# A change to a kernel

A Trainium2 kernel in raw Bass. Each change is traced through the code before it is run; then its result is given, and at the end why.

## The inputs

From the reference program:

~~~python
kernel_name = 'mk_conv_attn_hybrid_d2_conv_nchw128_1196d4'
~~~

The reference program's inputs, by name, type and shape:

~~~text
x: float32 [4, 128, 64, 64]
L0_conv_w_reduce: float32 [32, 128]
L0_conv_b_reduce: float32 [32]
L0_conv_w_span: float32 [392, 32]
L0_conv_b_span: float32 [392]
L1_attn_w_qkv: float32 [384, 128]
L1_attn_w_proj: float32 [128, 128]
L1_attn_b_proj: float32 [128]
L1_ffn_sigma: float32 [16]
L1_ffn_phi: float32 [4096, 16]
L1_ffn_M_u: float32 [4, 3, 128, 128]
L1_ffn_M_phi_plus: float32 [4, 16, 128, 128]
L1_ffn_M_phi_minus: float32 [4, 16, 128, 128]
L1_ffn_log_weights: float32 [4]
L1_ffn_gumbel: float32 [4]
~~~

## The kernel

This version passes the check below. Parts that the changes do not touch are left out, as marked.

~~~python
from contextlib import ExitStack
import concourse.bass as bass
from concourse import mybir
F32 = mybir.dt.float32
F16 = mybir.dt.float16
ALU = mybir.AluOpType
ACT = mybir.ActivationFunctionType
AX = mybir.AxisListType
P = 128
B = 4
IMG = 64
T = IMG * IMG
CH = 512
NCH = T // CH
ROWS = CH // IMG
KS = 7
DIL = 2
PAD = 6
GC = 8
CG = P // GC
CR = 32
TAPS = KS * KS
PW = IMG + 2 * PAD
POOL_TAPS = 4
PE_TAPS = KS - POOL_TAPS
PROD_ROWS = 4
# ... lines 27 to 33 left out
HD = P // HEADS
WIN = 64
NW = CH // WIN
NPAIR = NW // 2
NEG = -10000.0
NK = 16
NE = 4
AR = 3
HALF = T // 2
NBLK = HALF // P
NGRP = HALF // CH
PH_SCALE = 4096.0
# ... lines 46 to 57 stand in the diff
            return on.enter_context(nc.sbuf_tensor(name, shape, dt))
        def ps(name, shape, on):
            return on.enter_context(nc.psum_tensor(name, shape, F32))
# ... lines 61 to 73 stand in the diff
        st0 = ExitStack()
        with st0:
            flip = sb("flip", [P, P], on=st0)
            wq_raw = sb("wq_raw", [P, 3, P], on=st0)
            wp_raw = sb("wp_raw", [P, P], on=st0)
            gate_in = sb("gate_in", [P, 2, NE], on=st0)
            gate_t = sb("gate_t", [P, 8, NE], on=st0)
            gate_s = sb("gate_s", [P, 8], on=st0)
            sig_in = sb("sig_in", [P, 3, NK], on=st0)
# ... lines 83 to 91 stand in the diff
            weights_in = sem("weights_in")
            gate_ld = sem("gate_ld")
            phi_ld = sem("phi_ld")
            consts = sem("consts")
            ident0 = sem("ident0")
            wT_ready = sem("wT_ready")
            phi_rowmax = sem("phi_rowmax")
            phi_maxT = sem("phi_maxT")
            phi_max = sem("phi_max")
            phi_bc = sem("phi_bc")
            phi_scaled = sem("phi_scaled")
            phi_T = sem("phi_T")
            line_part = sem("line_part")
# ... lines 105 to 110 stand in the diff
            expd = sem("expd")
            sigd = sem("sigd")
            with nc.Block() as block:
                @block.sync
                def _(sp):
                    sp.dma_start(phi_in[:], phi.rearrange("(a l) k -> a l k", a=P)).then_inc(phi_ld, 16)
                    sp.dma_start(wq_raw[:], w_qkv.rearrange("(t p) c -> p t c", p=P)).then_inc(weights_in, 16)
                    sp.dma_start(wp_raw[:], w_proj).then_inc(weights_in, 16)
                    sp.dma_start(gate_in[:, 0], bass.AP(log_weights.tensor, 0, [[0, P], [1, NE]])).then_inc(gate_ld, 16)
# ... lines 120 to 127 stand in the diff
                    sp.wait_ge(gate_ld, 48)
                @block.gpsimd
                def _(pool):
                    nc.gpsimd.memset(ident[:], 0.0).then_inc(ident0, 1)
                    nc.gpsimd.memset(gn_avg[:], 1.0 / GN_CH).then_inc(ident0, 1)
                    nc.gpsimd.memset(flip[:], 0.0).then_inc(ident0, 1)
                    pool.wait_ge(ident0, 3)
                    nc.gpsimd.affine_select(out=ident[:], in_=ident[:], compare_op=ALU.not_equal, fill=1.0,
# ... lines 136 to 138 left out
                    gv = gn_avg[:].rearrange("p (g r) -> p g r", r=GN_CH)
# ... lines 140 to 145 left out
                                            channel_multiplier=-1).then_inc(consts, 1)
                    nc.gpsimd.memset(averager[:], 1.0 / P).then_inc(consts, 1)
                    nc.gpsimd.memset(one_row[:], 1.0).then_inc(consts, 1)
                    nc.gpsimd.memset(eps_col[:], LN_EPS).then_inc(consts, 1)
                    nc.gpsimd.memset(line32[:, :, HALF:], 0.0).then_inc(consts, 1)
                    nc.gpsimd.memset(line_sb[:, :, :, HALF:], 0.0).then_inc(consts, 1)
# ... lines 152 to 158 stand in the diff
                    pe.wait_ge(weights_in, 48)
                    for t in range(3):
                        nc.tensor.transpose(psA[:, t], wq_raw[:, t], ident[:])
                    nc.tensor.transpose(psA[:, 3], wp_raw[:], ident[:]).then_inc(wT_ready, 1)
                    pe.wait_ge(phi_rowmax, 1)
                    nc.tensor.transpose(psB[0:1, :], phi_m[:, 0:1], ident[:]).then_inc(phi_maxT, 1)
                    pe.wait_ge(phi_max, 1)
                    nc.tensor.matmul(psB[:, 0:1], one_row[:], phi_m[0:1, 1:2], start=True, stop=True).then_inc(phi_bc, 1)
                    pe.wait_ge(phi_scaled, 1)
                    for r in range(8):
                        if r >= 4:
                            pe.wait_ge(line_part, r - 3)
                        for j in range(4):
                            slot = (1 - j // 2) * 2 + j % 2
                            last = nc.tensor.matmul(psP[0:NK, r % 4, slot * P:(slot + 1) * P], phi_n[:, 4 * r + j],
                                                    flip[:], start=True, stop=True)
                        last.then_inc(phi_T, 1)
                @block.scalar
                def _(act):
# ... lines 178 to 184 left out
                    for r in range(8):
                        act.wait_ge(phi_T, r + 1)
                        for q in range(2):
                            src = psP[0:NK, r % 4, :].rearrange("p (j q a) -> p q j a", q=2, j=2)[:, q]
                            dst = line32[:, q, 0:HALF].rearrange("p (a l) -> p l a", l=16)[:, 14 - 2 * r:16 - 2 * r]
                            last = nc.scalar.activation(dst, src, ACT.Copy)
# ... lines 191 to 198 stand in the diff
                    def link(ins):
                        n[0] += 1
                        ins.then_inc(v0, 1)
                        dve.wait_ge(v0, n[0])
                    dve.wait_ge(gate_ld, 48)
                    link(nc.vector.tensor_tensor(gate_t[:, 0], gate_in[:, 0], gate_in[:, 1], ALU.add))
                    link(nc.vector.tensor_reduce(gate_s[:, 0:1], gate_t[:, 0], AX.X, ALU.max))
                    link(nc.vector.tensor_scalar(gate_t[:, 1], gate_t[:, 0], gate_s[:, 0:1], None, ALU.subtract))
                    link(nc.vector.memset(gate_s[:, 4:5], 1.0))
                    dve.wait_ge(expd, 1)
                    link(nc.vector.tensor_reduce(gate_s[:, 1:2], gate_t[:, 2], AX.X, ALU.add))
                    link(nc.vector.reciprocal(gate_s[:, 2:3], gate_s[:, 1:2]))
                    link(nc.vector.tensor_scalar(gate_t[:, 3], gate_t[:, 2], gate_s[:, 2:3], None, ALU.mult))
                    link(nc.vector.tensor_reduce(gate_s[:, 3:4], gate_t[:, 3], AX.X, ALU.max))
                    link(nc.vector.tensor_scalar(gate_t[:, 4], gate_t[:, 3], gate_s[:, 3:4], None, ALU.is_equal))
                    for i in range(NE):
                        link(nc.vector.tensor_tensor(gate_t[:, 5, i:i + 1], gate_t[:, 4, i:i + 1], gate_s[:, 4:5], ALU.mult))
                        link(nc.vector.tensor_tensor(gate_s[:, 4:5], gate_s[:, 4:5], gate_t[:, 5, i:i + 1], ALU.subtract))
                    link(nc.vector.tensor_tensor(gate_t[:, 6], gate_t[:, 5], gate_t[:, 3], ALU.subtract))
                    link(nc.vector.tensor_tensor(gate[:], gate_t[:, 6], gate_t[:, 3], ALU.add))
# ... lines 219 to 222 left out
                    nc.vector.tensor_reduce(phi_m[0:1, 1:2], psB[0:1, :], AX.X, ALU.max).then_inc(phi_max, 1)
# ... lines 224 to 226 left out
                    nc.vector.tensor_scalar(phi_n[:], phi_in[:], phi_m[:, 3:4], PH_SCALE, ALU.mult,
                                            ALU.mult).then_inc(phi_scaled, 1)
                    link(nc.vector.tensor_scalar(phi_m[:, 4:5], phi_m[:, 2:3], 1.0 / (PH_SCALE * U_SCALE), None, ALU.mult))
                    dve.wait_ge(sigd, 2)
                    for i in range(NE):
                        link(nc.vector.tensor_scalar(mix[:, i], sig_in[:, 2], gate[:, i:i + 1], phi_m[:, 4:5],
# ... lines 233 to 242 stand in the diff
                    link(nc.vector.tensor_copy(wprojT[:], psA[:, 3]))
        st1 = ExitStack()
        with st1:
            xpad = sb("xpad", [P, PW, PW], on=st1)
            red = sb("red", [KROWS, T], F16, on=st1)
            tapw = sb("tapw", [KROWS, TAPS, P], F16, on=st1)
            ws_raw = sb("ws_raw", [98, 4, 3, CR], on=st1)
            ws32 = sb("ws32", [KROWS, GC * TAPS], on=st1)
            ws_hi = sb("ws_hi", [KROWS, GC * TAPS], F16, on=st1)
            ws16 = sb("ws16", [KROWS, GC * TAPS], F16, on=st1)
# ... lines 253 to 302 left out
            with nc.Block() as block:
                @block.sync
                def _(sp):
                    for b in range(B):
                        sp.dma_start(X[:, b], x_v[:, b]).then_inc(x_in, 16)
                    for n in range(3):
                        sp.dma_start(wr_raw[n * CR:(n + 1) * CR], w_reduce).then_inc(cw_in, 16)
                        sp.dma_start(bred[n * CR:(n + 1) * CR, 0:1], b_reduce.rearrange("(c a) -> c a", a=1)).then_inc(cw_in, 16)
                        sp.dma_start(ws_raw[:, :, n], w_span.rearrange("(t r) o -> r t o", r=98)).then_inc(cw_in, 16)
                    sp.dma_start(ws32[3 * CR:KROWS, :], bass.AP(b_span.tensor, 0, [[0, 2], [1, GC * TAPS]])).then_inc(cw_in, 16)
                @block.gpsimd
                def _(pool):
# ... lines 315 to 324 left out
                    pool.sem_inc(pool_added, ADDS)
                    for b in range(B):
                        with pool.Fori(0, NCH, 1) as c:
                            g = b * NCH + c
                            for i in range(1, KS):
# ... lines 330 to 334 left out
                                nc.gpsimd.tensor_tensor(sums[:], prod[:, 0] if i == 1 else sums[:], prod[:, i % PROD_ROWS],
                                                        ALU.add).then_inc(pool_added, 1)
                @block.tensor
                def _(pe):
                    pe.sem_inc(summed, SUMMED)
                    pe.wait_ge(cw_in, 160)
                    for t in range(4):
                        last = nc.tensor.transpose(taps_ps[0:3 * CR, 0, t * 98:(t + 1) * 98],
# ... lines 343 to 397 left out
                def _(act):
# ... lines 399 to 515 left out
        XN = sb("XN", [P, B, 2 + T], on=stN)
# ... lines 517 to 608 left out
        with st2:
# ... lines 610 to 657 left out
            with nc.Block() as block:
# ... lines 659 to 685 left out
                def _(pe):
                    pe.sem_inc(v_mm, 1)
                    with pe.Fori(0, NG2, 1) as i:
# ... lines 689 to 717 left out
                        def heads(s):
# ... lines 719 to 721 left out
                            for a in range(2):
                                for n in range(NPAIR):
                                    last = nc.tensor.transpose(psV[:, a, n * P:(n + 1) * P],
# ... lines 725 to 727 left out
                            for n in range(NPAIR):
                                for w in range(2):
                                    for a in range(2):
                                        hp = slice(a * 2 * HD, (a + 1) * 2 * HD)
                                        tok = slice((2 * n + w) * WIN, (2 * n + w + 1) * WIN)
                                        last = nc.tensor.matmul(psO[hp, 1, tok], vs[:, s, 2 * n + w, hp],
# ... lines 734 to 747 left out
                def _(act):
                    act.sem_inc(pt_out, 1)
                    act.wait_ge(v_zero, 1)
                    with act.Fori(0, NG2, 1) as i:
                        g = i * 2
                        for s in range(2):
# ... lines 754 to 756 left out
                            for j in range(2):
                                half = slice(j * WIN, (j + 1) * WIN)
                                dst = vs[half, s].rearrange("p w (a j c) -> p (w a) j c", a=2, j=2)[:, :, j]
                                src = psV[half].rearrange("p b (w a j c) -> p (b w a) j c", a=2, j=2, c=HD)[:, :, j]
                                last = nc.scalar.activation(dst, src, ACT.Copy)
# ... lines 762 to 771 left out
                def _(dve):
# ... lines 773 to 775 left out
                    for b in range(B):
                        with dve.Fori(0, NCH // 2, 1) as i:
# ... lines 778 to 784 left out
                            def mask(s):
                                dve.wait_ge(s_mm, g + s + 1)
                                src = psS[:, :, s * NPAIR * WIN:(s + 1) * NPAIR * WIN].rearrange("p h (n k) -> p h n k", k=WIN)
# ... lines 788 to 790 left out
                            def shift(s):
# ... lines 792 to 796 left out
                            def normalise(s):
                                dve.wait_ge(exped, g + s + 1)
                                nc.vector.tensor_reduce(red1[:, s, 1], rows[s], AX.X, ALU.add).then_inc(sumd, 1)
# ... lines 800 to 802 left out
                                nc.vector.tensor_tensor(rows[s], rows[s], spread_row(red1[:, s, 2]),
                                                        ALU.mult).then_inc(probs, 1)
# ... lines 805 to 812 left out
                            for s in range(2):
                                dve.wait_ge(y_mm, g + s + 1)
                                xv = X[:, b, bass.ts(i * 2 + s, CH)]
                                nc.vector.scalar_tensor_tensor(out=xv, in0=psO[:, 0], scalar=bproj[:], in1=xv,
                                                               op0=ALU.add, op1=ALU.add).then_inc(y_out, 1)
        layer_norm("ln2")
        U = shared[:].bitcast(F16).rearrange("p (b q n h c) -> p b q n h c", b=B, q=2, n=NBLK, h=2)
        SEGS = []
        for A in range(NGRP):
# ... lines 822 to 824 left out
        with st3:
# ... lines 826 to 837 left out
            with nc.Block() as block:
                @block.sync
                def _(sp):
                    sp.dma_start(mu[:], m_u.rearrange("i a d e -> d i a e")).then_inc(mu_in, 16)
                    sp.wait_ge(mu_in, 16)
                @block.tensor
                def _(pe):
                    pe.wait_ge(mu_ready, NE)
                    for b in range(B):
                        for t in range(AG):
                            par, A = t // NGRP, t % NGRP
                            pe.wait_ge(ar_out, b * AG + (t - 2 if t >= 3 else 0))
                            for si, (c0, c1, ne) in enumerate(SEGS[A]):
                                for a in range(AR):
                                    lo = 2 + 2 * (A * CH + c0) + par - a
                                    last = nc.tensor.matmul(psA[:, t % 3, c0:c1], mu[:, ne - 1, a],
                                                            XN[:, b, lo:lo + 2 * (c1 - c0) - 1:2],
                                                            start=(a == 0), stop=(a == AR - 1))
                            last.then_inc(ar_mm, 1)
                            for r in (2 * t, 2 * t + 1) if UG == 2 * AG else (t,):
                                pe.wait_ge(u_lo, b * UG + (r - 2 if r >= 3 else 0))
                                for j in range(4):
                                    rp, rb = (4 * r + j) // NBLK, (4 * r + j) % NBLK
                                    first = 2 + rp + 2 * P * rb
                                    last = nc.tensor.transpose(psU[:, r % 3, j], XN[:, b, first:first + 2 * P - 1:2], ident[:])
                                last.then_inc(ut_mm, 1)
                @block.scalar
                def _(act):
# ... lines 866 to 872 left out
                def _(dve):
                    dve.wait_ge(mu_in, 16)
                    nc.vector.tensor_scalar(mu[:, 0], mu[:, 0], gate[:, 0:1], None, ALU.mult).then_inc(mu_ready, 1)
                    for e in range(1, NE):
                        dve.wait_ge(mu_ready, e)
                        nc.vector.scalar_tensor_tensor(out=mu[:, e], in0=mu[:, e], scalar=gate[:, e:e + 1],
                                                       in1=mu[:, e - 1], op0=ALU.mult, op1=ALU.add).then_inc(mu_ready, 1)
                    for b in range(B):
                        for t in range(AG):
                            par, A = t // NGRP, t % NGRP
                            dve.wait_ge(ar_mm, b * AG + t + 1)
                            lo = 2 * A * CH + par
                            xv = X[:, b, lo:lo + 2 * CH - 1:2]
                            nc.vector.tensor_tensor(xv, psA[:, t % 3], xv, ALU.add).then_inc(ar_out, 1)
                            for r in (2 * t, 2 * t + 1) if UG == 2 * AG else (t,):
                                rp, rb = 4 * r // NBLK, 4 * r % NBLK
                                dve.wait_ge(u_hi, b * UG + r + 1)
                                nc.vector.scalar_tensor_tensor(out=U[:, b, rp, rb:rb + 4, 1], in0=psU[:, r % 3],
                                                               scalar=U_SCALE, in1=U[:, b, rp, rb:rb + 4, 0],
                                                               op0=ALU.mult, op1=ALU.subtract).then_inc(u_lo, 1)
# ... lines 893 to 906 stand in the diff
            m_in = sem("m_in")
            v_step = sem("v_step")
            v_step_pool = sem("v_step_pool")
            v_ready = sem("v_ready")
            v_ready_pool = sem("v_ready_pool")
            mk_ready = sem("mk_ready")
            msum_ready = sem("msum_ready")
            mt_step = sem("mt_step")
            c_mm = sem("c_mm")
            w_mm = sem("w_mm")
# ... lines 917 to 1105 stand in the diff
def kernel(**inputs):
    import numpy as np
    import concourse.bacc as bacc
    from concourse.bass_utils import run_bass_kernel_spmd
    nc = bacc.Bacc("TRN2", target_bir_lowering=False, num_devices=1)
    arrays, args = {}, []
    for name in _INS:
        a = np.ascontiguousarray(inputs[name])
        arrays[f"in_{name}"] = a
        args.append(nc.dram_tensor(f"in_{name}", a.shape, mybir.dt.from_np(a.dtype), kind="ExternalInput").ap())
    out = nc.dram_tensor("out_x", inputs["x"].shape, F32, kind="ExternalOutput").ap()
# ... lines 1117 to 1119 left out
~~~

## The check

Each version is built for the chip and then run in the instruction-level simulator with its race detector on. The run must end, and the outputs must be finite and agree with the reference within bounds. A version can fail by a data race, a semaphore race, a deadlock, NaN or inf, wrong values, a read of memory that it has not written, or a refusal by the build. The simulator fills memory that was never written with NaN and refuses most reads of bytes that still belong to an earlier tile.

## Change 1, to the kernel above

~~~diff
--- before.py
+++ after.py
@@ -46,12 +46,16 @@
 U_SCALE = 256.0
 HC = CH // 2
 LINE = P + HALF
-SW = HALF + 1
+F_FROM = HALF - 2 * CH - HC
+G_FROM = F_FROM - HC
+F_W = HALF + 1 - F_FROM
+G_W = HALF + P - CH + 1 - G_FROM
+H_W = HALF + P - 2 * CH + 1
 def program(nc, x, w_reduce, b_reduce, w_span, b_span, w_qkv, w_proj, b_proj,
             sigma, phi, m_u, m_plus, m_minus, log_weights, gumbel, out):
     x_v = x.rearrange("b c h w -> c b (h w)")
     out_v = out.rearrange("b c h w -> c b (h w)")
-    lines = nc.dram_tensor("filter_lines", [NK, 2, 4, LINE], F16, kind="Internal").ap()
+    lines = nc.dram_tensor("filter_lines", [NK, 2, 8, LINE], F16, kind="Internal").ap()
     top = ExitStack()
     with top:
         def sb(name, shape, dt=F32, on=top):
@@ -61,13 +65,14 @@
         def sem(name):
             return top.enter_context(nc.semaphore(name))
         X = sb("X", [P, B, T])
-        ident = sb("ident", [P, P])
-        averager = sb("averager", [P, P])
-        gn_avg = sb("gn_avg", [P, P])
+        weights = sb("weights", [P, 8, P])
+        ident = weights[:, 0]
+        averager = weights[:, 1]
+        gn_avg = weights[:, 2]
         eps_col = sb("eps_col", [P, 1])
-        one_row = sb("one_row", [1, P])
-        wqkvT = sb("wqkvT", [P, 3, P])
-        wprojT = sb("wprojT", [P, P])
+        one_row = weights[0:1, 7]
+        wqkvT = weights[:, 3:6]
+        wprojT = weights[:, 6]
         bproj = sb("bproj", [P, 1])
         mix = sb("mix", [P, NE, NK])
         gate = sb("gate", [P, NE])
@@ -83,9 +88,12 @@
             phi_in = sb("phi_in", [P, 32, NK], on=st0)
             phi_n = sb("phi_n", [P, 32, NK], on=st0)
             phi_m = sb("phi_m", [P, 6], on=st0)
-            line32 = sb("line32", [NK, 2, HALF + HC], on=st0)
-            sum32 = sb("sum32", [NK, 2, HALF], on=st0)
-            line_sb = sb("line_sb", [NK, 2, 4, LINE], F16, on=st0)
+            line32 = sb("line32", [NK, 2, HALF + HC + CH], on=st0)
+            scratch = X[0:NK].rearrange("p b t -> p (b t)").rearrange("p (q z) -> p q z", q=2)
+            g32 = scratch[:, :, 0:HALF]
+            h32 = scratch[:, :, HALF:2 * HALF + HC]
+            k32 = scratch[:, :, 2 * HALF + HC:3 * HALF + HC]
+            line_sb = sb("line_sb", [NK, 2, 8, LINE], F16, on=st0)
             psA = ps("psA", [P, 4, P], st0)
             psB = ps("psB", [P, P], st0)
             psP = ps("psP", [P, 4, CH], st0)
@@ -105,6 +113,7 @@
             line_sum = sem("line_sum")
             line_hi = sem("line_hi")
             line_lo = sem("line_lo")
+            line_lo_pool = sem("line_lo_pool")
             line_zero = sem("line_zero")
             lines_out = sem("lines_out")
             v0 = sem("v0")
@@ -120,8 +129,9 @@
                     sp.dma_start(gate_in[:, 1], bass.AP(gumbel.tensor, 0, [[0, P], [1, NE]])).then_inc(gate_ld, 16)
                     sp.dma_start(sig_in[:, 0], bass.AP(sigma.tensor, 0, [[0, P], [1, NK]])).then_inc(gate_ld, 16)
                     sp.dma_start(bproj[:], b_proj.rearrange("(c a) -> c a", a=1)).then_inc(weights_in, 16)
-                    sp.wait_ge(line_hi, 2)
+                    sp.wait_ge(line_hi, 4)
                     sp.wait_ge(line_lo, 2)
+                    sp.wait_ge(line_lo_pool, 2)
                     sp.dma_start(lines, line_sb[:]).then_inc(lines_out, 16)
                     sp.wait_ge(lines_out, 16)
                     sp.wait_ge(weights_in, 48)
@@ -152,7 +162,12 @@
                     pool.wait_ge(consts, 8)
                     pool.wait_ge(line_hi, 1)
                     nc.gpsimd.tensor_tensor(line_sb[:, :, 1, 0:HALF], line32[:, :, 0:HALF], line_sb[:, :, 0, 0:HALF],
-                                            ALU.subtract).then_inc(line_lo, 1)
+                                            ALU.subtract).then_inc(line_lo_pool, 1)
+                    pool.wait_ge(line_sum, 2)
+                    pool.wait_ge(line_hi, 3)
+                    pool.wait_ge(line_lo_pool, 1)
+                    nc.gpsimd.tensor_tensor(line_sb[:, :, 5, 0:HALF], h32[:, :, 0:HALF], line_sb[:, :, 4, 0:HALF],
+                                            ALU.subtract).then_inc(line_lo_pool, 1)
                 @block.tensor
                 def _(pe):
                     pe.wait_ge(consts, 8)
@@ -191,8 +206,9 @@
                         last.then_inc(line_part, 1)
                     act.wait_ge(line_part, 8)
                     nc.scalar.activation(line_sb[:, :, 0, 0:HALF], line32[:, :, 0:HALF], ACT.Copy).then_inc(line_hi, 1)
-                    act.wait_ge(line_sum, 1)
-                    nc.scalar.activation(line_sb[:, :, 2, 0:HALF], sum32[:], ACT.Copy).then_inc(line_hi, 1)
+                    for n, src in enumerate((g32, h32[:, :, 0:HALF], k32)):
+                        act.wait_ge(line_sum, n + 1)
+                        nc.scalar.activation(line_sb[:, :, 2 * n + 2, 0:HALF], src, ACT.Copy).then_inc(line_hi, 1)
                 @block.vector
                 def _(dve):
                     n = [0]
@@ -233,10 +249,17 @@
                                                      ALU.mult, ALU.mult))
                     dve.wait_ge(consts, 8)
                     dve.wait_ge(line_part, 8)
-                    nc.vector.tensor_tensor(sum32[:], line32[:, :, 0:HALF], line32[:, :, HC:HC + HALF], ALU.add).then_inc(line_sum, 1)
-                    dve.wait_ge(line_sum, 1)
+                    nc.vector.tensor_tensor(g32, line32[:, :, 0:HALF], line32[:, :, HC:HC + HALF], ALU.add).then_inc(line_sum, 1)
+                    nc.vector.tensor_tensor(h32, line32[:, :, 0:HALF + HC], line32[:, :, CH:CH + HALF + HC],
+                                            ALU.add).then_inc(line_sum, 1)
+                    dve.wait_ge(line_sum, 2)
+                    nc.vector.tensor_tensor(k32, h32[:, :, 0:HALF], h32[:, :, HC:HC + HALF], ALU.add).then_inc(line_sum, 1)
                     dve.wait_ge(line_hi, 2)
-                    nc.vector.tensor_tensor(line_sb[:, :, 3, 0:HALF], sum32[:], line_sb[:, :, 2, 0:HALF],
+                    nc.vector.tensor_tensor(line_sb[:, :, 3, 0:HALF], g32, line_sb[:, :, 2, 0:HALF],
+                                            ALU.subtract).then_inc(line_lo, 1)
+                    dve.wait_ge(line_sum, 3)
+                    dve.wait_ge(line_hi, 4)
+                    nc.vector.tensor_tensor(line_sb[:, :, 7, 0:HALF], k32, line_sb[:, :, 6, 0:HALF],
                                             ALU.subtract).then_inc(line_lo, 1)
                     dve.wait_ge(wT_ready, 1)
                     nc.vector.tensor_copy(wqkvT[:], psA[:, 0:3])
@@ -893,14 +916,20 @@
         stN.close()
         st4 = ExitStack()
         with st4:
-            S = sb("S", [P, 2, 4, SW], F16, on=st4)
-            V = sb("V", [P, B, 2, NGRP - 1, 2, 2, P], F16, on=st4)
+            SF = sb("SF", [P, 2, 2, F_W], F16, on=st4)
+            SG = sb("SG", [P, 2, 2, G_W], F16, on=st4)
+            SH = sb("SH", [P, 2, 4, H_W], F16, on=st4)
+            HB = HC // P
+            V = sb("V", [P, 2, 2, 6 * HB, 2, P], F16, on=st4)
+            VD_AT = 3 * HB
+            D_AT = 4 * HB
             m_raw = sb("m_raw", [P, 2, NE, P], on=st4)
             mt = sb("mt", [P, 2, NE, P], on=st4)
             mk = sb("mk", [P, NE], on=st4)
-            conv_sb = sb("conv_sb", [P, NGRP, CH], on=st4)
-            w_sb = sb("w_sb", [P, 2, HC], on=st4)
-            psC = ps("psC", [P, NGRP, CH], st4)
+            conv_sb = sb("conv_sb", [P, 2, CH], on=st4)
+            w_sb = weights[:, 0:4].rearrange("p (s a) c -> p s (a c)", s=2)
+            d_sb = weights[:, 4:8].rearrange("p a c -> p (a c)")
+            psC = ps("psC", [P, 4, CH], st4)
             psW = ps("psW", [P, 2, CH], st4)
             psY = ps("psY", [P, 2, CH], st4)
             f_in = [sem("f_in0"), sem("f_in1")]
@@ -917,189 +946,257 @@
             w_out = sem("w_out")
             c_out_act = sem("c_out_act")
             c_out_dve = sem("c_out_dve")
+            d_used = sem("d_used")
             m_mm = sem("m_mm")
             y_added = sem("y_added")
             stored = sem("stored")
-            ITEMS = B * 2 * NGRP
-            FIRSTS = ITEMS // NGRP
-            LATER = ITEMS - FIRSTS
+            PASSES = B // 2
+            GROUPS = 4
+            KINDS = 5
+            CHUNK = (0, 1, None, 2, 3)
+            BANK = (0, 1, 2, 3, 1)
+            UNITS = GROUPS * KINDS
+            WS = GROUPS * (KINDS - 1)
+            MIX = GROUPS * NGRP
+            AHEAD = 3
+            UNIT = [(n // (2 * KINDS), n // KINDS % 2, n % KINDS) for n in range(UNITS)]
+            MIXED = [n for n in range(UNITS) if CHUNK[n % KINDS] is not None]
             V_TMP = (NGRP - 1) * HC
-            ITEM = [(n // (2 * NGRP), n // NGRP % 2, n % NGRP) for n in range(ITEMS)]
-            def later(n):
-                return n // NGRP * (NGRP - 1) + max(n % NGRP - 1, 0)
-            def v_pieces(eng, ops, batches, tmp, step, ready):
-                t = tmp.rearrange("p (g i c) -> p g i c", g=NGRP - 1, i=2)
-                n = 0
-                for b in batches:
-                    for par in range(2):
-                        u = U[:, b, par, 0:NBLK - 4].rearrange("p (g a i) h c -> p a h g i c", a=2, i=2)
-                        v = V[:, b, par].rearrange("p g i h c -> p h g i c")
-                        ops.tensor_tensor(t, u[:, 0, 0], u[:, 1, 0], ALU.subtract).then_inc(step, 1)
-                        eng.wait_ge(step, n + 1)
-                        ops.tensor_tensor(t, t, u[:, 0, 1], ALU.add).then_inc(step, 1)
-                        eng.wait_ge(step, n + 2)
-                        ops.tensor_tensor(t, t, u[:, 1, 1], ALU.subtract).then_inc(step, 1)
-                        eng.wait_ge(step, n + 3)
-                        ops.tensor_copy(v[:, 0], t).then_inc(step, 1)
-                        eng.wait_ge(step, n + 4)
-                        ops.tensor_tensor(v[:, 1], t, v[:, 0], ALU.subtract).then_inc(step, 1)
-                        n += 5
+            def w_no(n):
+                return n // KINDS * (KINDS - 1) + max(n % KINDS - 1, 0)
+            def differences(eng, ops, b, slot, tmp, step, ready, done):
+                n = done
+                for par in range(2):
+                    u = U[:, b, par]
+                    v = V[:, slot, par].rearrange("p n h c -> p h n c")
+                    pairs = u[:, 0:NBLK - 4].rearrange("p (g a i) h c -> p a h g i c", a=2, i=HB)
+                    chunks = u[:, 0:8].rearrange("p (a n) h c -> p a h n c", a=2)
+                    half = tmp[:, 0:V_TMP].rearrange("p (g i c) -> p g i c", g=NGRP - 1, i=HB)
+                    whole = tmp[:, 0:CH].rearrange("p (n c) -> p n c", c=P)
+                    both = tmp[:, CH:CH + HC].rearrange("p (n c) -> p n c", c=P)
+                    v_half = v[:, :, 0:VD_AT].rearrange("p h (g i) c -> p h g i c", i=HB)
+                    for out, in0, in1, op in (
+                            (half, pairs[:, 0, 0], pairs[:, 1, 0], ALU.subtract),
+                            (half, half, pairs[:, 0, 1], ALU.add),
+                            (half, half, pairs[:, 1, 1], ALU.subtract),
+                            (v_half[:, 0], half, None, None),
+                            (v_half[:, 1], half, v_half[:, 0], ALU.subtract),
+                            (whole, chunks[:, 0, 0], chunks[:, 1, 0], ALU.subtract),
+                            (whole, whole, chunks[:, 0, 1], ALU.add),
+                            (whole, whole, chunks[:, 1, 1], ALU.subtract),
+                            (v[:, 0, D_AT:], whole, None, None),
+                            (v[:, 1, D_AT:], whole, v[:, 0, D_AT:], ALU.subtract),
+                            (both, whole[:, 0:HB], whole[:, HB:], ALU.subtract),
+                            (v[:, 0, VD_AT:D_AT], both, None, None),
+                            (v[:, 1, VD_AT:D_AT], both, v[:, 0, VD_AT:D_AT], ALU.subtract)):
+                        if in1 is None:
+                            last = ops.tensor_copy(out, in0)
+                        else:
+                            last = ops.tensor_tensor(out, in0, in1, op)
+                        n += 1
+                        last.then_inc(step, 1)
                         eng.wait_ge(step, n)
                 eng.sem_inc(ready, 1)
+            STEPS = 2 * 13
             with nc.Block() as block:
                 @block.gpsimd
                 def _(pool):
-                    def load_lines(q, at):
-                        pool.dma_start(S[:, q], bass.AP(lines.tensor, at, [[1, P], [LINE, 4], [1, SW]])).then_inc(f_in[q], 16)
-                    def load_matrices(at):
+                    def load_lines(q, k):
+                        at = (2 * k + q) * (8 * LINE)
+                        pool.dma_start(SF[:, q], bass.AP(lines.tensor, at + F_FROM, [[1, P], [LINE, 2], [1, F_W]])).then_inc(f_in[q], 16)
+                        pool.dma_start(SG[:, q], bass.AP(lines.tensor, at + 2 * LINE + G_FROM, [[1, P], [LINE, 2], [1, G_W]])).then_inc(f_in[q], 16)
+                        pool.dma_start(SH[:, q], bass.AP(lines.tensor, at + 4 * LINE, [[1, P], [LINE, 4], [1, H_W]])).then_inc(f_in[q], 16)
+                    def load_matrices(k):
                         for sign, m in enumerate((m_plus, m_minus)):
-                            pool.dma_start(m_raw[:, sign], bass.AP(m.tensor, at, [[P, P], [NK * P * P, NE], [1, P]])).then_inc(m_in, 16)
+                            pool.dma_start(m_raw[:, sign], bass.AP(m.tensor, k * (P * P), [[P, P], [NK * P * P, NE], [1, P]])).then_inc(m_in, 16)
+                    def reload(done, k):
+                        pool.wait_ge(c_mm, (2 * done - 1) * UNITS)
+                        load_lines(0, k)
+                        pool.wait_ge(msum_ready, 2 * done)
+                        load_matrices(k)
+                        pool.wait_ge(c_mm, 2 * done * UNITS)
+                        load_lines(1, k)
                     load_lines(0, 0)
                     load_matrices(0)
-                    load_lines(1, 4 * LINE)
-                    v_pieces(pool, nc.gpsimd, (2, 3), mt[:].rearrange("p q e c -> p (q e c)")[:, 0:V_TMP], v_step_pool, v_ready_pool)
-                    with pool.Fori(1, NK, 1) as k:
-                        pool.wait_ge(c_mm, (2 * k - 1) * ITEMS)
-                        load_lines(0, (2 * k) * (4 * LINE))
-                        pool.wait_ge(msum_ready, 2 * k)
-                        load_matrices(k * (P * P))
-                        pool.wait_ge(c_mm, 2 * k * ITEMS)
-                        load_lines(1, (2 * k + 1) * (4 * LINE))
+                    load_lines(1, 0)
+                    for p in range(PASSES):
+                        if p:
+                            reload(p * NK, 0)
+                            pool.wait_ge(y_added, 2 + 2 * p * NK * MIX)
+                        differences(pool, nc.gpsimd, 2 * p + 1, 1, mt[:].rearrange("p q e c -> p (q e c)"),
+                                    v_step_pool, v_ready_pool, p * STEPS)
+                        with pool.Fori(1, NK, 1) as k:
+                            reload(p * NK + k, k)
                 @block.sync
                 def _(sp):
-                    sp.wait_ge(y_added, 2 + 2 * NK * ITEMS)
-                    for b in range(B):
-                        sp.dma_start(out_v[:, b], X[:, b]).then_inc(stored, 16)
+                    for p in range(PASSES):
+                        sp.wait_ge(y_added, 2 + 2 * (p + 1) * NK * MIX)
+                        for b in (2 * p, 2 * p + 1):
+                            sp.dma_start(out_v[:, b], X[:, b]).then_inc(stored, 16)
                     sp.wait_ge(stored, 16 * B)
                 @block.tensor
                 def _(pe):
-                    pe.sem_inc(m_mm, NGRP)
-                    def phase(k, q):
-                        f = 2 * k + q
-                        def triple(out, blocks, which, y, width, first, final):
-                            z = HALF - y
+                    pe.sem_inc(m_mm, 2)
+                    def phase(p, k, q):
+                        f = 2 * (p * NK + k) + q
+                        def triple(out, blocks, line, y, width, first, final):
+                            skewed, high, z_from = line
+                            z = HALF - y - z_from
                             stop = z - width
                             for ul, fl in ((0, 0), (1, 0), (0, 1)):
                                 last = nc.tensor.matmul(out, blocks[:, ul],
-                                                        S[:, q, which + fl, z:(stop if stop >= 0 else None):-1],
+                                                        skewed[:, q, high + fl, z:(stop if stop >= 0 else None):-1],
                                                         start=(first and ul == 0 and fl == 0), stop=(final and fl == 1),
                                                         skip_group_check=True)
                             return last
+                        f_line, g_line = (SF, 0, F_FROM), (SG, 0, G_FROM)
+                        h_line, k_line = (SH, 0, 0), (SH, 2, 0)
                         def conv(n):
-                            b, par, A = ITEM[n]
+                            slot, par, kind = UNIT[n]
+                            A = CHUNK[kind]
+                            bank = psC[:, BANK[kind]]
                             src = par ^ q
                             shift = 0 if (q == 1 and par == 0) else 1
+                            u = U[:, 2 * p + slot, src]
+                            v = V[:, slot, src]
+                            shares = [(u[:, 4 * a:4 * a + 4], v[:, HB * a:HB * (a + 1)], ln, d) for a, ln, d in (
+                                (), ((0, (f_line, g_line), 1),), (), ((1, (h_line, k_line), 2),),
+                                ((2, (f_line, g_line), 1), (0, (h_line, k_line), 3)))[kind]]
+                            if A is None:
+                                shares = [(v[:, D_AT:], v[:, VD_AT:D_AT], (f_line, g_line), 2)]
+                            if shares:
+                                pe.wait_ge(w_out, f * WS + w_no(n) + 1)
+                                for x, (_, v_blocks, ln, d) in enumerate(shares):
+                                    for i in range(HB):
+                                        last = triple(psW[:, w_no(n) % 2, 0:HC], v_blocks[:, i], ln[0],
+                                                      shift + d * CH - i * P, HC, x == 0 and i == 0,
+                                                      x == len(shares) - 1 and i == HB - 1)
+                                last.then_inc(w_mm, 1)
+                            if kind == 0:
+                                pe.wait_ge(c_out_act, 1 + f * GROUPS + n // KINDS)
+                            else:
+                                pe.wait_ge(c_out_dve, AHEAD + f * WS + n // KINDS * (KINDS - 1) + (0, 0, -2, -1, 1)[kind])
+                            if A is not None:
+                                for i in range(4):
+                                    last = triple(bank[:, i * P:], u[:, 4 * A + i], f_line, shift, CH - i * P, i == 0, i == 3)
+                            for x, (blocks, _, ln, d) in enumerate(shares):
+                                for i in range(HB):
+                                    triple(bank[:, 0:HC], blocks[:, HB + i], ln[1],
+                                           shift + d * CH - i * P, HC, A is None and i == 0, False)
+                                    last = triple(bank[:, HC:], blocks[:, i], ln[1],
+                                                  shift + d * CH + HC - i * P, HC, False, True)
+                            last.then_inc(c_mm, 1)
+                        def mixdown(m):
+                            n = MIXED[m]
+                            A = CHUNK[UNIT[n][2]]
                             if A:
-                                pe.wait_ge(w_out, f * LATER + later(n) + 1)
-                                for a in range(A):
-                                    for i in range(2):
-                                        last = triple(psW[:, later(n) % 2, 0:HC], V[:, b, src, a, i], 0,
-                                                      shift + (A - a) * CH - i * P, HC,
-                                                      a == 0 and i == 0, a == A - 1 and i == 1)
-                                last.then_inc(w_mm, 1)
-                            if A:
-                                pe.wait_ge(c_out_dve, f * LATER + n // NGRP * (NGRP - 1) + A)
+                                pe.wait_ge(c_out_dve, AHEAD + f * WS + w_no(n) + 1)
                             else:
-                                pe.wait_ge(c_out_act, 1 + f * FIRSTS + n // NGRP)
-                            for i in range(4):
-                                last = triple(psC[:, A, i * P:], U[:, b, src, 4 * A + i], 0, shift, CH - i * P, i == 0, i == 3)
-                            for a in range(A):
-                                for i in range(2):
-                                    triple(psC[:, A, 0:HC], U[:, b, src, 4 * a + 2 + i], 2,
-                                           shift + (A - a) * CH - i * P, HC, False, False)
-                                    last = triple(psC[:, A, HC:], U[:, b, src, 4 * a + i], 2,
-                                                  shift + (A - a) * CH + HC - i * P, HC, False, True)
-                            last.then_inc(c_mm, 1)
-                        def mixdown(n):
-                            b, par, A = ITEM[n]
-                            if A:
-                                pe.wait_ge(c_out_dve, NGRP - 1 + f * LATER + later(n) + 1)
-                            else:
-                                pe.wait_ge(c_out_act, 1 + f * FIRSTS + n // NGRP + 1)
-                            pe.wait_ge(y_added, f * ITEMS + n + 1)
+                                pe.wait_ge(c_out_act, 1 + f * GROUPS + n // KINDS + 1)
+                            pe.wait_ge(y_added, f * MIX + m + 1)
                             for si, (c0, c1, ne) in enumerate(SEGS[A]):
-                                last = nc.tensor.matmul(psY[:, n % 2, c0:c1], mt[:, q, ne - 1],
-                                                        conv_sb[:, A, c0:c1], start=(si == 0),
+                                last = nc.tensor.matmul(psY[:, m % 2, c0:c1], mt[:, q, ne - 1],
+                                                        conv_sb[:, m % 2, c0:c1], start=(si == 0),
                                                         stop=True, skip_group_check=True)
                             last.then_inc(m_mm, 1)
-                        pe.wait_ge(f_in[q], 16 * k + 16)
+                        pe.wait_ge(f_in[q], 48 * (p * NK + k) + 48)
                         conv(0)
                         conv(1)
                         pe.wait_ge(mt_step, 1 + f * NE + NE)
-                        for n in range(2, ITEMS):
-                            mixdown(n - 2)
+                        for n in range(2, UNITS):
+                            if n - 2 in MIXED:
+                                mixdown(MIXED.index(n - 2))
                             conv(n)
-                        mixdown(ITEMS - 2)
-                        mixdown(ITEMS - 1)
-                    pe.wait_ge(v_ready, 1)
-                    pe.wait_ge(v_ready_pool, 1)
-                    with pe.Fori(0, NK, 1) as k:
-                        phase(k, 0)
-                        phase(k, 1)
+                        mixdown(MIX - 2)
+                        mixdown(MIX - 1)
+                    for p in range(PASSES):
+                        pe.wait_ge(v_ready, p + 1)
+                        pe.wait_ge(v_ready_pool, p + 1)
+                        with pe.Fori(0, NK, 1) as k:
+                            phase(p, k, 0)
+                            phase(p, k, 1)
                 @block.scalar
                 def _(act):
                     act.sem_inc(c_out_act, 1)
                     act.sem_inc(w_out, 2)
-                    with act.Fori(0, NK, 1) as k:
-                        for q in range(2):
-                            f = 2 * k + q
-                            for n in range(ITEMS):
-                                if n % NGRP == 0:
-                                    act.wait_ge(c_mm, f * ITEMS + n + 1)
-                                    act.wait_ge(m_mm, f * ITEMS + n + 1)
-                                    nc.scalar.activation(conv_sb[:, 0], psC[:, 0], ACT.Copy).then_inc(c_out_act, 1)
-                                else:
-                                    act.wait_ge(w_mm, f * LATER + later(n) + 1)
-                                    act.wait_ge(c_out_dve, NGRP - 1 + f * LATER + max(later(n) - 1, 0))
-                                    nc.scalar.activation(w_sb[:, later(n) % 2], psW[:, later(n) % 2, 0:HC],
-                                                         ACT.Copy).then_inc(w_out, 1)
+                    for p in range(PASSES):
+                        with act.Fori(0, NK, 1) as k:
+                            for q in range(2):
+                                f = 2 * (p * NK + k) + q
+                                for n in range(UNITS):
+                                    if n % KINDS == 0:
+                                        m = MIXED.index(n)
+                                        act.wait_ge(c_mm, f * UNITS + n + 1)
+                                        act.wait_ge(m_mm, f * MIX + m + 1)
+                                        nc.scalar.activation(conv_sb[:, m % 2], psC[:, BANK[0]], ACT.Copy).then_inc(c_out_act, 1)
+                                    else:
+                                        act.wait_ge(w_mm, f * WS + w_no(n) + 1)
+                                        act.wait_ge(c_out_dve, AHEAD + f * WS + max(w_no(n) - 1, 0))
+                                        nc.scalar.activation(w_sb[:, w_no(n) % 2], psW[:, w_no(n) % 2, 0:HC],
+                                                             ACT.Copy).then_inc(w_out, 1)
                 @block.vector
                 def _(dve):
-                    v_pieces(dve, nc.vector, (0, 1), conv_sb[:].rearrange("p a c -> p (a c)")[:, 0:V_TMP], v_step, v_ready)
-                    dve.wait_ge(v_ready_pool, 1)
-                    dve.sem_inc(c_out_dve, NGRP - 1)
+                    dve.sem_inc(c_out_dve, AHEAD)
                     dve.sem_inc(y_added, 2)
                     dve.sem_inc(mt_step, 1)
-                    with dve.Fori(0, NK, 1) as k:
-                        for q in range(2):
-                            f = 2 * k + q
-                            def mix_matrices():
-                                dve.wait_ge(m_in, 32 * k + 32)
-                                dve.wait_ge(mt_step, 1 + f * NE)
-                                nc.vector.tensor_scalar(mk[:], mix[:, :, bass.ds(k, 1)].rearrange("p e a -> p (e a)"), 1.0, None,
-                                                        ALU.mult).then_inc(mk_ready, 1)
-                                nc.vector.tensor_tensor(mt[:, q], m_raw[:, 0], m_raw[:, 1],
-                                                        ALU.subtract if q else ALU.add).then_inc(msum_ready, 1)
-                                dve.wait_ge(mk_ready, f + 1)
-                                dve.wait_ge(msum_ready, f + 1)
-                                nc.vector.tensor_scalar(mt[:, q, 0], mt[:, q, 0], mk[:, 0:1], None, ALU.mult).then_inc(mt_step, 1)
-                                for e in range(1, NE):
-                                    dve.wait_ge(mt_step, 1 + f * NE + e)
-                                    nc.vector.scalar_tensor_tensor(out=mt[:, q, e], in0=mt[:, q, e], scalar=mk[:, e:e + 1],
-                                                                   in1=mt[:, q, e - 1], op0=ALU.mult, op1=ALU.add).then_inc(mt_step, 1)
-                            def combine(n):
-                                A = n % NGRP
-                                dve.wait_ge(c_mm, f * ITEMS + n + 1)
-                                dve.wait_ge(w_out, 2 + f * LATER + later(n) + 1)
-                                dve.wait_ge(m_mm, f * ITEMS + n + 1)
-                                w = w_sb[:, later(n) % 2]
-                                nc.vector.tensor_tensor(conv_sb[:, A, 0:HC], psC[:, A, 0:HC], w, ALU.add)
-                                nc.vector.tensor_tensor(conv_sb[:, A, HC:], psC[:, A, HC:], w,
-                                                        ALU.subtract).then_inc(c_out_dve, 1)
-                            def add(n):
-                                b, par, A = ITEM[n]
-                                dve.wait_ge(m_mm, NGRP + f * ITEMS + n + 1)
-                                lo = 2 * A * CH + par
-                                xv = X[:, b, lo:lo + 2 * CH - 1:2]
-                                nc.vector.tensor_tensor(xv, psY[:, n % 2], xv, ALU.add).then_inc(y_added, 1)
-                            mix_matrices()
-                            for n in range(ITEMS):
-                                if n % NGRP:
-                                    combine(n)
-                                if n >= 2:
-                                    add(n - 2)
-                            add(ITEMS - 2)
-                            add(ITEMS - 1)
+                    def phase(p, k, q):
+                        f = 2 * (p * NK + k) + q
+                        def mix_matrices():
+                            dve.wait_ge(m_in, 32 * (p * NK + k) + 32)
+                            dve.wait_ge(mt_step, 1 + f * NE)
+                            nc.vector.tensor_scalar(mk[:], mix[:, :, bass.ds(k, 1)].rearrange("p e a -> p (e a)"), 1.0, None,
+                                                    ALU.mult).then_inc(mk_ready, 1)
+                            nc.vector.tensor_tensor(mt[:, q], m_raw[:, 0], m_raw[:, 1],
+                                                    ALU.subtract if q else ALU.add).then_inc(msum_ready, 1)
+                            dve.wait_ge(mk_ready, f + 1)
+                            dve.wait_ge(msum_ready, f + 1)
+                            nc.vector.tensor_scalar(mt[:, q, 0], mt[:, q, 0], mk[:, 0:1], None, ALU.mult).then_inc(mt_step, 1)
+                            for e in range(1, NE):
+                                dve.wait_ge(mt_step, 1 + f * NE + e)
+                                nc.vector.scalar_tensor_tensor(out=mt[:, q, e], in0=mt[:, q, e], scalar=mk[:, e:e + 1],
+                                                               in1=mt[:, q, e - 1], op0=ALU.mult, op1=ALU.add).then_inc(mt_step, 1)
+                        def combine(n):
+                            kind = n % KINDS
+                            dve.wait_ge(c_mm, f * UNITS + n + 1)
+                            dve.wait_ge(w_out, 2 + f * WS + w_no(n) + 1)
+                            dve.wait_ge(c_out_dve, AHEAD + f * WS + w_no(n))
+                            w = w_sb[:, w_no(n) % 2]
+                            bank = psC[:, BANK[kind]]
+                            if CHUNK[kind] is None:
+                                dst = d_sb
+                            else:
+                                m = MIXED.index(n)
+                                dst = conv_sb[:, m % 2]
+                                dve.wait_ge(m_mm, f * MIX + m + 1)
+                            if kind >= 3:
+                                nc.vector.tensor_tensor(dst, bank, d_sb, ALU.add if kind == 3 else ALU.subtract).then_inc(d_used, 1)
+                                dve.wait_ge(d_used, 2 * (f * GROUPS + n // KINDS) + kind - 2)
+                                bank = dst
+                            nc.vector.tensor_tensor(dst[:, 0:HC], bank[:, 0:HC], w, ALU.add)
+                            nc.vector.tensor_tensor(dst[:, HC:], bank[:, HC:], w, ALU.subtract).then_inc(c_out_dve, 1)
+                        def add(m):
+                            slot, par, kind = UNIT[MIXED[m]]
+                            dve.wait_ge(m_mm, 2 + f * MIX + m + 1)
+                            lo = 2 * CHUNK[kind] * CH + par
+                            xv = X[:, 2 * p + slot, lo:lo + 2 * CH - 1:2]
+                            nc.vector.tensor_tensor(xv, psY[:, m % 2], xv, ALU.add).then_inc(y_added, 1)
+                        mix_matrices()
+                        for n in range(UNITS):
+                            if n % KINDS:
+                                combine(n)
+                            if n - 2 in MIXED:
+                                add(MIXED.index(n - 2))
+                        add(MIX - 2)
+                        add(MIX - 1)
+                    for p in range(PASSES):
+                        if p:
+                            dve.wait_ge(y_added, 2 + 2 * p * NK * MIX)
+                        differences(dve, nc.vector, 2 * p, 0, conv_sb[:].rearrange("p a c -> p (a c)"), v_step, v_ready,
+                                    p * STEPS)
+                        dve.wait_ge(v_ready_pool, p + 1)
+                        with dve.Fori(0, NK, 1) as k:
+                            phase(p, k, 0)
+                            phase(p, k, 1)
 _INS = ['x', 'L0_conv_w_reduce', 'L0_conv_b_reduce', 'L0_conv_w_span', 'L0_conv_b_span', 'L1_attn_w_qkv',
         'L1_attn_w_proj', 'L1_attn_b_proj', 'L1_ffn_sigma', 'L1_ffn_phi', 'L1_ffn_M_u', 'L1_ffn_M_phi_plus',
         'L1_ffn_M_phi_minus', 'L1_ffn_log_weights', 'L1_ffn_gumbel']
~~~

### Trace

1. Hunks in order.
 - Constants: F_FROM=768, G_FROM=512, F_W=1281, G_W=1153, H_W=1153; DRAM `lines` goes from 4 to 8 rows.
 - `weights` [P,8,P] replaces six tensors; ident, averager, gn_avg, wqkvT, wprojT and one_row become views.
 - st0: line32 widens to 2816; g32, h32, k32 lie in X[0:16]; line_sb gets 8 rows; new semaphore line_lo_pool.
 - SP, Pool, ACT and DVE of the first block produce the h and k lines.
 - st4: S becomes SF, SG, SH; V is per pass; conv_sb has 2 slots; w_sb and d_sb lie in `weights`; psC has banks reused through BANK.
 - The last block: two passes of two batches, 20 units per phase, new counts throughout.

2. Space in st4, per partition. X and U are 65536 each and weights is 4096. SF 10248, SG 9224, SH 18448. V is 2·2·12·2·128·2 = 24576. m_raw, mt and conv_sb are 4096 each. Sum: 209952, plus a few hundred for mix, gate, mk, bproj and eps_col. The old version had S 32784, conv_sb 8192, w_sb 2048 and the same remainder: 210960. The new total is 1008 bytes smaller than one that built, and under about 212,800. In st0, line_sb is 69632 and line32 22528 beside X; far from the limit. PSUM in st4: 4+2+2 = 8 banks.

3. Scratch in X. Each q half has 8192 floats: g32 0..2047, h32 2048..4351, k32 4352..6399; disjoint. X's real data first arrives through `sp.dma_start(X[:, b], x_v[:, b])` in the next block. Are the scratch readers finished? SP waits `line_hi, 4`, `line_lo, 2`, `line_lo_pool, 2`; those cover ACT's three copies, DVE's two subtractions and Pool's h read. Every scratch reader is before the end of that block.

4. First block, ordering. DVE issues g (line_sum 1), h (2), waits 2, then k (3). ACT reads g, h, k after 1, 2, 3. Pool reads h32 and row 4 after line_sum 2 and line_hi 3. DVE reads row 2 after line_hi 2 and row 6 after line_hi 4. line_hi comes from ACT alone, line_lo now from DVE alone, line_lo_pool from Pool alone, so no count can be met by another engine. All rows 0..7 get 0:HALF, and `line_sb[:, :, :, HALF:]` zeroes the tails. h reads line32 up to 2304+512 = 2816, whose tail from HALF is zeroed by Pool under consts 8, which DVE waits for. Magnitude: up to four terms of 4096 is 16384, inside fp16.

5. Views in `weights`. ident, averager and the rest occupy distinct rows; one_row is row 7 on partition 0. w_sb takes rows 0..3 and d_sb rows 4..7 in st4. Does anything in st4 still need ident or wqkvT? The printed block has no transpose and no such operand. All start at partition 0, so two-SBUF-input DVE operations share a start quadrant.

6. Line loads. SF ends at 768+127+1280 = 2175, the last element of LINE 2176. SG ends at 1791, SH at 1279. Rows are f at 0, g at `2 * LINE`, h and k at `4 * LINE`. Three DMAs of 16 give 48, and PE waits `48 * (p * NK + k) + 48`, the full total. A reload of q=0 follows c_mm (2·done−1)·20: for done=16 that is 620, exactly after f=30; q=1 follows 640. m_raw reloads after msum_ready 32. These close.

7. Index ranges in `triple`. f: least y is 0, so z=1280=F_W−1; greatest y is 1025, z=255, stop −1 becomes None. g: least y=384, z=1152=G_W−1; greatest 1024+256+1=1281, z=255. h: least 896, z=1152; greatest y 1537, z=511. k: greatest 1793, z=255. All inside.

8. Algebra. With w=T_d(x0−x1), low = w+(T_d+T_(d−HC))x1 and high = (T_(d+HC)+T_d)x0−w; the code uses `blocks[:, HB + i]` at d·CH for low, `blocks[:, i]` at +HC for high, and combine adds then subtracts w. For chunks 2 and 3, D=T2(x0−x1); out2=D+(T1+T2)x1 and out3=(T2+T3)x0−D. h at d=2 is T2+T1, at d=3 T3+T2; kind 3 adds d_sb and kind 4 subtracts it. Kind 4 also takes T1·x2 from f and g. Signs agree.

9. `differences`. u[:,0:12] splits 3·2·2; half is 768 floats, whole 512, both 512..767, so tmp of 1024 suffices. Thirteen operations per parity, each followed by a wait on the running count; 26=STEPS. V blocks: 0..5 halves, 6..7 VD, 8..11 D; all written before v_ready. For p=1 both engines wait y_added 514, after every mixdown and hence every conv read. Pool's temporary mt is protected by DVE's `v_ready_pool, p + 1`; conv_sb by PE's v_ready before any c_mm.

10. PSUM flags. For kind 2 there is no diagonal; the low half at i=0 has start and clears the bank, and the high half then finds clear bits and overwrites, as the Trainium skill's PSUM page says. For other kinds the diagonal i=0 spans 512 columns with start. psW starts once per unit, in its own bank. Closed.

11. Bank reuse, BANK=(0,1,2,3,1). Kind 1 waits 3+16f+4g, all earlier combines, so kind 4 of the last group has left bank 1. Kind 2 waits 4g−2, its own previous combine; kind 3 waits 4g−1; kind 4 waits 4g+1, kind 1 of this group. At g=0, f=0 the values are 3, 1, 2, 4; kind 4 truly needs one combine. Kind 0 waits c_out_act. No bank is overwritten while read.

12. conv_sb, psY and w_sb. Writing slot m%2 waits m_mm f·16+m+1; with 2 preset that means mixdown m−2 is done. psY waits y_added f·16+m+1, add m−2. psW waits w_out for w_no−2; w_sb waits combine w_no−2.

13. DVE hazards in combine. Kind 3 reads d_sb, written by kind 2: `dve.wait_ge(c_out_dve, AHEAD + f * WS + w_no(n))` needs that combine finished. The in-place second stage waits d_used 2·(4f+g)+1, or +2 for kind 4. Only psC is a PSUM input in each operation.

14. Could it deadlock? PE before conv(n) does mixdown(n−2), needing combine(n−2) (for kind 0 ACT's copy) and add of unit n−4 or earlier; DVE has done its share by the end of iteration n−2. Add(n−2) comes after combine(n), and conv(n) precedes both. Kind 4 needs combine n−3; kind 1 needs unit n−2. Units 18 and 19 are drained as m=14, 15. At f+1, conv(1) needs all combines of f, which have no later dependency. At the pass change DVE waits for its own adds, Pool for the same, PE for both ready counts; no cycle.

15. Output. After y_added 514, SP stores batches 0 and 1 while adds go to 2 and 3; at 1026 it stores the rest.

16. Weighing. Nothing found is met as a fault. The riskiest new access is d_sb read and bank 1 reused by kind 4, closed by the c_out_dve waits; the uses of the views in left-out lines are unseen. Forecast: it should pass.

Verdict before the run: it passes the check (chance of passing: 87 in 100).

### Result

The version passed the check.

## Why change 1 passed

A near version failed with a semaphore race:

~~~text
SemaphoreRace: Pool (I-91) waits for semaphore $115 line_lo >= 1, which can be met by Pool (I-87) (incremented it to 1) and also by DVE (I-252) (incremented it to 2): on hardware the wait may pass after either.
~~~

From that version to this one:

~~~diff
--- before.py
+++ after.py
@@ -114,4 +114,5 @@
             line_hi = sem("line_hi")
             line_lo = sem("line_lo")
+            line_lo_pool = sem("line_lo_pool")
             line_zero = sem("line_zero")
             lines_out = sem("lines_out")
@@ -130,5 +131,6 @@
                     sp.dma_start(bproj[:], b_proj.rearrange("(c a) -> c a", a=1)).then_inc(weights_in, 16)
                     sp.wait_ge(line_hi, 4)
-                    sp.wait_ge(line_lo, 4)
+                    sp.wait_ge(line_lo, 2)
+                    sp.wait_ge(line_lo_pool, 2)
                     sp.dma_start(lines, line_sb[:]).then_inc(lines_out, 16)
                     sp.wait_ge(lines_out, 16)
@@ -161,10 +163,10 @@
                     pool.wait_ge(line_hi, 1)
                     nc.gpsimd.tensor_tensor(line_sb[:, :, 1, 0:HALF], line32[:, :, 0:HALF], line_sb[:, :, 0, 0:HALF],
-                                            ALU.subtract).then_inc(line_lo, 1)
+                                            ALU.subtract).then_inc(line_lo_pool, 1)
                     pool.wait_ge(line_sum, 2)
                     pool.wait_ge(line_hi, 3)
-                    pool.wait_ge(line_lo, 1)
+                    pool.wait_ge(line_lo_pool, 1)
                     nc.gpsimd.tensor_tensor(line_sb[:, :, 5, 0:HALF], h32[:, :, 0:HALF], line_sb[:, :, 4, 0:HALF],
-                                            ALU.subtract).then_inc(line_lo, 1)
+                                            ALU.subtract).then_inc(line_lo_pool, 1)
                 @block.tensor
                 def _(pe):
~~~

The easiest place to break is Pool's wait between its two subtractions in the first block. In the near version Pool's row 1 subtraction, Pool's row 5 subtraction and DVE's two subtractions all raised `line_lo`, while Pool waited for `line_lo >= 1`.

The message says that wait could be met by Pool (I-87) or by DVE (I-252). I-87 is likely the row 1 subtraction and I-252 likely DVE's row 3 subtraction. Pool waits `line_hi, 1` and DVE waits `line_hi, 2`, but nothing makes Pool finish before DVE, so either can arrive first. The rule comes from the message: a wait must not be open to an increment that it does not count and that is ordered neither after the wait nor after the increments it counts.

Here `.then_inc(line_lo_pool, 1)` and `pool.wait_ge(line_lo_pool, 1)` give Pool a count that only Pool raises, and `line_lo` is left to DVE. SP's wait for 4 becomes `line_lo, 2` and `line_lo_pool, 2`, so the store to `lines` still follows all four subtractions.

In the printed code rows 1 and 5 are disjoint and row 5 reads `h32` and row 4, so no data clash from an early pass is visible. What it would do on a chip was not run.

The trace in hindsight. Step 4 decided it: `line_lo now from DVE alone, line_lo_pool from Pool alone` is exactly what separates this version from the near one. Recounted and confirmed: the st4 sum of 209952 bytes against 210960, the reload values 620 and 640, the thresholds 514 and 1026, the bank waits 3, 1, 2 and 4 at the first group, and the last mixdowns m=14 and m=15 for units 18 and 19. Step 16 left open the views of `weights` in left-out lines; the pass settles that doubt for the simulator only. Step 10 rests on the PSUM rule of the Trainium skill for the cleared half-bank; the pass agrees with it but shows nothing about silicon.

To carry over. When a change adds a wait on a semaphore that two engines raise, check whether another engine's increment can meet the count; if the wait does not count that increment and nothing orders it after the wait or after the increments that the wait counts, look for a separate semaphore per engine and for the final wait split to match.
